# A change to a kernel

A Trainium2 kernel in raw Bass. Each change is traced through the code before it is run; then its result is given, and at the end why.

## The inputs

The reference program's inputs, by name, type and shape:

~~~text
x: float32 [4, 128, 128]
ctx_1024: float32 [4, 2048, 128]
mask_BxSxS2_bk1: bool [4, 128, 2048]
L0_xattn_Wq: float32 [128, 128]
L0_xattn_bq: float32 [128]
L0_xattn_Wk: float32 [128, 128]
L0_xattn_bk: float32 [128]
L0_xattn_Wv: float32 [128, 128]
L0_xattn_bv: float32 [128]
L0_xattn_Wo: float32 [128, 128]
L0_xattn_bo: float32 [128]
L0_attn_rms_w: float32 [128]
L0_attn_in_proj_w: float32 [128, 800]
L0_attn_in_proj_b: float32 [800]
L0_attn_conv_w: float32 [256, 4]
L0_attn_conv_b: float32 [256]
L0_attn_gate_w: float32 [256, 112]
L0_attn_gate_b: float32 [112]
L0_attn_log_dt_scale: float32 [16]
L0_attn_Q_w: float32 [256, 256]
L0_attn_readout_w: float32 [32, 256]
L0_attn_out_w: float32 [256, 128]
L0_attn_gn_w: float32 [256]
L0_attn_gn_b: float32 [256]
L0_attn_D_param: float32 [256]
L0_ffn_kernel: float32 [128, 128]
L0_ffn_bias: float32 [128]
L0_ffn_a: float32 [128, 16]
L0_ffn_b: float32 [16, 128]
~~~

## The kernel

This version passes the check below. Parts that the changes do not touch are left out, as marked.

~~~python
from contextlib import ExitStack
import concourse.bass as bass
from concourse import mybir
ALU = mybir.AluOpType
ACT = mybir.ActivationFunctionType
F32 = mybir.dt.float32
BF16 = mybir.dt.bfloat16
U8 = mybir.dt.uint8
U16 = mybir.dt.uint16
I32 = mybir.dt.int32
AX = mybir.AxisListType
P = 128
NB = 4
S = 128
DM = 128
NK = 2048
H = 16
DH = DM // H
BLK = 512
KT = BLK // P
TOK = NB * S
DI = 256
HD = DI // H
C = 4
NC = S // C
NPAIR = C * (C - 1) // 2
BIG = 1.0e30
SCALE = float(DH) ** -0.5
EPS_LN = 1e-5
EPS_RMS = 1e-6
GN = 16
LN2 = 0.6931471805599453
ONES_PAIR = 1.0 + 0x3F80 / 2.0 ** 23
NBLK = NK // BLK
UNITS = 2 * KT
ALL_MASKED = NB * (NK - BLK) // 2 * 0x0101
K_LEVEL = [0, 1, 2, 0, 1, 0]
Q_LEVEL = [0, 0, 0, 1, 1, 2]
NTERM = len(K_LEVEL)
MROW = NTERM * DH
VEC = {n: i for i, n in enumerate(
# ... lines 42 to 45 left out
NVEC = len(VEC)
def perceiver_kernel(nc, x, ctx_t, mask, wq, wk, wv, wo, vec, rows, ident, avg, heads, w_in, w_gate, w_q, w_read,
                     w_out, ffn_w, ffn_at, ffn_b, out):
    ctx = ExitStack()
    with ctx:
        def sb(name, shape, dt=F32):
            return ctx.enter_context(nc.sbuf_tensor(name, shape, dt))
        def pb(name, shape, dt=F32):
            return ctx.enter_context(nc.psum_tensor(name, shape, dt))
        def sem(name):
            return ctx.enter_context(nc.semaphore(name))
        scratch = nc.dram_tensor("scratch", [2 * DI + 2 * H + 9 * H, TOK], F32, kind="Internal").ap()
        ROW_K, ROW_Q, ROW_V, ROW_G = 0, DI, 2 * DI, 2 * DI + 2 * H
        ROW_N = ROW_G + 7 * H
        x_sb = sb("x_sb", [P, NB, DM])
        ctx_sb = sb("ctx_sb", [P, NB, BLK])
        mask_sb = sb("mask_sb", [P, NB, NK], U8)
# ... lines 63 to 99 left out
        q_stack = sb("q_stack", [P, H, TOK], BF16)
# ... lines 101 to 116 left out
        def chain_view(stack, half):
            flat = stack[:, :, :].rearrange("p h k -> p (h k)").bitcast(F32)
            return flat[:, 2048 * half:2048 * (half + 1)]
# ... lines 120 to 127 left out
        SLOT = C + 1
        NS = (NC + 1) * SLOT
# ... lines 130 to 132 left out
        def carve(n):
            at[0] += n
            return flat2[:, at[0] - n:at[0]]
# ... lines 136 to 179 left out
        T = dict(zip(names, room))
        ab, ee, uu, lnu, corr, sp = (pair(v_flat, 3 + i) for i in range(6))
# ... lines 182 to 207 left out
        some_open = sb("some_open", [P, 1])
        go_general = sb("go_general", [1, 1], I32)
# ... lines 210 to 217 left out
        SA = [pb(f"SA{i}", [P, BLK]) for i in range(2)]
        SB = [pb(f"SB{i}", [P, 2, BLK]) for i in range(2)]
        MI = pb("MI", [P, BLK])
        OT = pb("OT", [P, BLK])
        s_x, s_vec, s_id, s_wq, s_wk, s_wv, s_wo, s_rows = (sem(n) for n in (
            "s_x", "s_vec", "s_id", "s_wq", "s_wk", "s_wv", "s_wo", "s_rows"))
        s_ctx = [sem(f"s_ctx{i}") for i in range(2)]
        s_mask = sem("s_mask")
        s_mask_rest = sem("s_mask_rest")
# ... lines 227 to 231 left out
        ot_zeroed = sem("ot_zeroed")
# ... lines 233 to 245 left out
        k_done = sem("k_done")
        k_copied = sem("k_copied")
        k_split_done = sem("k_split_done")
        k_stacked = [sem(f"k_stacked{b}") for b in range(NB)]
        v_done = sem("v_done")
        v_copied = sem("v_copied")
        score_done = sem("score_done")
        max_done = sem("max_done")
        mneg_done = sem("mneg_done")
        mT_done = sem("mT_done")
        mT_copied = sem("mT_copied")
        m_stacked = sem("m_stacked")
        unit_scored = sem("unit_scored")
        unit_exp = sem("unit_exp")
        unit_pv = sem("unit_pv")
        o_copied = sem("o_copied")
        oT_done = sem("oT_done")
        attn_done = sem("attn_done")
        aT_done = sem("aT_done")
        aT_copied = sem("aT_copied")
        wo_done = sem("wo_done")
        x1_done = sem("x1_done")
        stored = sem("stored")
        act_done = sem("act_done")
        xb_done = sem("xb_done")
# ... lines 271 to 327 left out
        count_done = sem("count_done")
        flag_done = sem("flag_done")
# ... lines 330 to 353 left out
        rq_done = sem("rq_done")
        turn_done = sem("turn_done")
        chunks_done = sem("chunks_done")
        pool_retrieved = sem("pool_retrieved")
        norms_summed = sem("norms_summed")
        g_masked = sem("g_masked")
        g_fade_arg = sem("g_fade_arg")
        g_fade = sem("g_fade")
        g_merged = sem("g_merged")
        g_step = sem("g_step")
        dve_post = sem("dve_post")
        PRE = H // 2
        AHEAD_UNITS = 6
        def heads_of_unit(n):
            first = H + 2 * n + min(n, AHEAD_UNITS)
            return [h for h in range(first, first + (3 if n < AHEAD_UNITS else 2)) if h < NB * H]
        def col(name, n=P):
            return vec_sb[0:n, VEC[name]:VEC[name] + 1]
        kc = chunked(k_ch, C)
        qc = chunked(q_ch, C)
        g1 = pair_tmp[:, 0:HD * NC * 3].rearrange("p (d c j) -> p d c j", d=HD, j=3)
        inner_c = chunked(inner, C)
        tot = [tot_buf[:, NC * 2 * i:NC * 2 * (i + 1)].rearrange("p (a c) -> p a c", a=2) for i in range(2)]
        FIRST_CHUNKS = 8
        DVE_CHUNKS = 4
        POOL_CHUNKS = [(0, 8), (8, 8), (16, 8), (24, NC - DVE_CHUNKS - 24)]
        def retrieve(eng, run, settle, c0, n):
            cs = slice(c0, c0 + n)
# ... lines 382 to 397 left out
        def _(sp):
            sp.dma_start(x_sb[:, :, :], x.rearrange("b s d -> s b d")).then_inc(s_x, 16)
            sp.dma_start(wk_sb[:, :], wk).then_inc(s_wk, 16)
            sp.dma_start(ctx_sb[:, 0, :], ctx_t[0, :, NK - BLK:NK]).then_inc(s_ctx[0], 16)
            sp.dma_start(wq_sb[:, :], wq).then_inc(s_wq, 16)
            sp.dma_start(ctx_sb[:, 1:NB, :], ctx_t[1:NB, :, NK - BLK:NK].rearrange("b d k -> d b k")).then_inc(s_ctx[1], 16)
            sp.dma_start(wv_sb[:, :], wv).then_inc(s_wv, 16)
            sp.dma_start(rows_sb[:, :, :], rows).then_inc(s_rows, 16)
            sp.dma_start(wo_sb[:, :], wo).then_inc(s_wo, 16)
            for b in range(NB):
                sp.wait_ge(k_split_done, b + 1)
                sp.wait_ge(kst_filled if b else kst0_filled, b or 3)
                for t in range(NTERM):
                    sp.dma_start(k_stack[b][DH * t:DH * (t + 1), :, :], k_split[:, b, K_LEVEL[t], :])\
                      .then_inc(k_stacked[b], 16)
                if b == 0:
                    sp.wait_ge(q_split_done, 1)
                    sp.wait_ge(qst_filled, 1)
                    for t in range(NTERM // 2):
                        sp.dma_start(q_stack[DH * t:DH * (t + 1), :, :], q_split[:, Q_LEVEL[t], :]).then_inc(q_stacked_lo, 16)
                    sp.dma_start(mask_sb[:, :, 0:NK - BLK], mask.rearrange("b q k -> q b k")[:, :, 0:NK - BLK])\
                        .then_inc(s_mask_rest, 16)
            sp.wait_ge(flag_done, 1)
            with sp.If(sp.value_load(go_general[0:1, 0:1]) != 0):
                for b in range(NB):
                    sp.wait_ge(k_stacked[b], 16 * NTERM)
                sp.wait_ge(mask_ready, NB)
                with sp.Fori(0, NB) as b:
                    with sp.Fori(0, NBLK) as k:
                        n = b * NBLK + k
                        sp.wait_ge(g_merged, n + 1)
                        sp.dma_start(ctx_sb[:, 0, :], ctx_t[bass.ds(b, 1), :, bass.ds(k * BLK, BLK)]
                                     .rearrange("o d k -> d (o k)")).then_inc(g_ctx, 16)
                        sp.dma_start(mask_sb[:, 0, 0:BLK], mask[bass.ds(b, 1), :, bass.ds(k * BLK, BLK)]
# ... lines 432 to 436 left out
                        sp.wait_ge(mT_copied, n + 2)
                        sp.dma_start(q_cur[MROW:MROW + 3, :, :], m_t[:, 0, :]).then_inc(m_stacked, 16)
            with sp.Else():
                sp.nop()
            sp.nop()
            sp.wait_ge(x1_done, 1)
            for dst, src in ((w_in_sb[:, :], w_in), (w_gate_sb[:, :, :], w_gate), (w_q_sb[:, :, :], w_q),
                             (w_rd[:, :, :], w_read[0]), (w_rs[:, :, :], w_read[1]), (w_out_sb[:, :, :], w_out),
                             (fw_sb[:, :], ffn_w), (fat_sb[:, :], ffn_at), (fb_sb[:, :], ffn_b), (avg_sb[:, :], avg), (heads_sb[:, :, :], heads)):
                sp.dma_start(dst, src).then_inc(s_late, 16)
            sp.wait_ge(kp_copied, 2)
            sp.dma_start(scratch[ROW_K:ROW_K + DI, :].rearrange("(i p) t -> p i t", i=2), kq_rows[:, 0:2, :])\
# ... lines 449 to 492 left out
        def _(pool):
            pool.memset(q_stack[:, :, :].bitcast(F32), 0.0).then_inc(qst_filled, 1)
            pool.memset(v_ones[:, :, :, :, DH:DH + 1], 1.0).then_inc(v_ones_set, 1)
            pool.memset(k_stack[1][:, :, :].bitcast(F32), ONES_PAIR).then_inc(kst_filled, 1)
# ... lines 497 to 515 left out
            G = nc.gpsimd
# ... lines 517 to 523 left out
            for i in range(2):
                pool.wait_ge(kp_copied, i + 1)
                G.tensor_tensor(squares[:, i, :], kq_rows[:, i, :], kq_rows[:, i, :], ALU.mult).then_inc(squared, 1)
            pool.tensor_scalar(w_rs[:, :, :], w_rs[:, :, :], col("sgn"), 1.0, ALU.mult, ALU.mult).then_inc(wrs_done, 1)
            pool.wait_ge(k_loaded, 32)
            G.tensor_tensor(g1[:, :, :, 0:2], kc[:, :, :, 2:4], kc[:, :, :, 1:2].to_broadcast([P, HD, NC, 2]), ALU.mult)\
# ... lines 530 to 536 left out
            def run(ins):
                pool_n[0] += 1
                ins.then_inc(pool_done, 1)
            def settle():
                pool.wait_ge(pool_done, pool_n[0])
            def twist(re, im, dst, src, by, p0, p1):
                run(G.tensor_tensor(p0, src, by[0], ALU.mult))
                run(G.tensor_tensor(p1, src, by[1], ALU.mult))
                settle()
                run(G.tensor_tensor(re(dst), re(p0), im(p1), ALU.subtract))
                run(G.tensor_tensor(im(dst), im(p0), re(p1), ALU.add))
# ... lines 548 to 551 left out
            for r, off in enumerate((1, 2)):
                X, Y = inside[r % 2], inside[1 - r % 2]
# ... lines 554 to 563 left out
            while off < NC:
                X, Y = tot[r % 2], tot[1 - r % 2]
# ... lines 566 to 585 left out
            def product(dst, x0, x1_):
                run(G.tensor_tensor(T[dst][:, :], T[x0][:, :], T[x1_][:, :], ALU.mult))
                settle()
# ... lines 589 to 614 left out
        def _(act):
# ... lines 616 to 619 left out
            act.wait_ge(ln_var, 1)
            nc.scalar.activation(lnv[:, :], mv[:, :, 1], ACT.Ln, bias=col("eps_ln")).then_inc(act_done, 1)
            act.wait_ge(act_done, 1)
            nc.scalar.activation(rstd[:, :], lnv[:, :], ACT.Exp, scale=-0.5).then_inc(ln_rstd, 1)
            def k_evac(b):
                act.wait_ge(k_done, b + 1)
                src = SB[b // 2][:, b % 2, :]
                nc.scalar.activation(k_f[:, b, :], src, ACT.Identity, bias=col("bk")).then_inc(k_copied, 1)
                nc.scalar.activation(k_split[:, b, 0, :], src, ACT.Identity, bias=col("bk")).then_inc(k_copied, 1)
            act.wait_ge(xnT_done, 1)
            nc.scalar.activation(xn_t[:, :], MI[:, :], ACT.Copy).then_inc(xnT_copied, 1)
            k_evac(0)
            act.wait_ge(q_done, 1)
            nc.scalar.activation(q_f[:, :], SA[0][:, :], ACT.Identity, bias=col("bq")).then_inc(q_copied, 1)
            nc.scalar.activation(q_split[:, 0, :], SA[0][:, :], ACT.Identity, bias=col("bq")).then_inc(q_copied, 1)
            k_evac(1)
            mask_q = mask.rearrange("b q k -> q b k")
            act.dma_start(mask_sb[:, :, NK - BLK:NK], mask_q[:, :, NK - BLK:NK]).then_inc(s_mask, 16)
            k_evac(2)
            k_evac(3)
            def v_evac(b):
                act.wait_ge(v_done, b + 1)
                nc.scalar.activation(v_ones[:, b, :, :, 0:DH],
                                     SB[b // 2][:, b % 2, :].rearrange("p (t h d) -> p t h d", t=KT, h=H), ACT.Copy)\
                    .then_inc(v_copied, 1)
            act.wait_ge(v_ones_set, 1)
            for b in range(NB):
                v_evac(b)
            def m_evac(b, part=None):
                act.wait_ge(mT_done, b + 2 if b else part + 1)
                rows_ = 3 * H if b else 24
                nc.scalar.activation(m_t[0:rows_, b if part != 1 else NB, :], MI[0:rows_, 0:S // 2].bitcast(BF16), ACT.Copy)\
                    .then_inc(mT_copied, 1)
            def m_stack(b, part, src):
                act.dma_start(q_stack[MROW:MROW + 3, 8 * part:8 * part + 8, S * b:S * (b + 1)], src).then_inc(m_stacked, 16)
            act.wait_ge(s_mask_rest, 16)
            nc.scalar.activation(probs_flat.bitcast(BF16)[:, 0:NB * (NK - BLK) // 2].rearrange("p (b k) -> p b k", b=NB),
                                 mask_sb[:, :, 0:NK - BLK].bitcast(U16), ACT.Copy, accum_out=mask_sum[:, :])\
                .then_inc(sum_done, 1)
            def general_block(n):
                act.wait_ge(g_kproj, n + 1)
                for dst in (k_f[:, 0, :], k_split[:, 0, 0, :]):
                    nc.scalar.activation(dst, SB[0][:, 0, :], ACT.Identity, bias=col("bk")).then_inc(g_kcopied, 1)
                act.wait_ge(g_fade_arg, n + 1)
                nc.scalar.activation(fade[:, :], fade_arg[:, :], ACT.Exp, scale=SCALE).then_inc(g_fade, 1)
                act.wait_ge(mT_done, n + 2)
                nc.scalar.activation(m_t[:, 0, :], MI[0:3 * H, 0:S], ACT.Copy).then_inc(mT_copied, 1)
                for u in range(UNITS):
                    act.wait_ge(unit_scored, n * UNITS + u + 1)
                    if u >= 2:
                        act.wait_ge(unit_pv, n * UNITS + u - 1)
                    nc.scalar.activation(probs[:, u % 2, :, :],
                                         SB[u % 2][:, :, :].rearrange("p a (c s) -> p (a c) s", c=4),
                                         ACT.Exp, scale=SCALE).then_inc(unit_exp, 1)
                act.wait_ge(unit_pv, n * UNITS + UNITS)
                nc.scalar.activation(o_sb[:, 0, :], OT[:, :], ACT.Copy).then_inc(o_copied, 1)
            m_evac(0, 0)
            act.wait_ge(flag_done, 1)
            with act.If(act.value_load(go_general[0:1, 0:1]) != 0):
                with act.Fori(0, NB) as b:
# ... lines 680 to 683 left out
            with act.Else():
                act.wait_ge(mT_copied, 1)
                m_stack(0, 0, m_t[0:24, 0, :])
                for n in range(8 * NB):
# ... lines 688 to 691 left out
                    nc.scalar.activation(probs[:, n % 3, :, :], SB[n % 2][:, :, :].rearrange("p a (c s) -> p (a c) s", c=4),
                                         ACT.Exp, scale=SCALE).then_inc(unit_exp, 1)
                    if u == 0 and b >= 1:
                        act.wait_ge(unit_pv, n)
                        nc.scalar.activation(o_sb[:, (b - 1) % 2, :], OT[:, :], ACT.Copy).then_inc(o_copied, 1)
                    if u == 2 and b >= 1:
                        act.wait_ge(aT_done, b)
                        nc.scalar.activation(attn_t[:, (b - 1) % 2, :], MI[:, 0:S], ACT.Copy).then_inc(aT_copied, 1)
                    if n == 1:
                        m_evac(0, 1)
                        act.wait_ge(mT_copied, 2)
                        m_stack(0, 1, m_t[0:24, NB, :])
                    if u == (5 if b else 6) and b + 1 < NB:
                        m_evac(b + 1)
                        act.wait_ge(mT_copied, b + 3)
                        for part in range(2):
                            m_stack(b + 1, part, m_t[24 * part:24 * part + 24, b + 1, :])
                act.wait_ge(unit_pv, 8 * NB)
                nc.scalar.activation(o_sb[:, (NB - 1) % 2, :], OT[:, :], ACT.Copy).then_inc(o_copied, 1)
                act.wait_ge(aT_done, NB)
                nc.scalar.activation(attn_t[:, (NB - 1) % 2, :], MI[:, 0:S], ACT.Copy).then_inc(aT_copied, 1)
            act.nop()
            def root_recip(dst, tmp, src, eps, ready, value, done, scale=1.0):
                act.wait_ge(ready, value)
                n = act_n[0] = act_n[0] + 1
                nc.scalar.activation(tmp, src, ACT.Ln, bias=eps, scale=scale).then_inc(act_done, 1)
                act.wait_ge(act_done, n)
                nc.scalar.activation(dst, tmp, ACT.Exp, scale=-0.5).then_inc(done, 1)
# ... lines 720 to 723 left out
            act.wait_ge(xnT_done, 2)
            nc.scalar.activation(xr_t[:, :], MI[:, :], ACT.Copy, scale=col("rms")).then_inc(xnT_copied, 1)
            act.wait_ge(pad_zeroed, 1)
            for i in range(2):
                act.wait_ge(xg_done, i + 1)
                nc.scalar.activation(xg[:, i, :, 3:], SB[0][:, i, :].rearrange("p (b t) -> p b t", b=NB), ACT.Identity,
                                     bias=col(f"xg_b{i}")).then_inc(xg_copied, 1)
            for i in range(2):
                act.wait_ge(kp_done, i + 1)
                nc.scalar.activation(kq_rows[:, i, :], SB[1][:, i, :], ACT.Identity, bias=col(f"k_b{i}")).then_inc(kp_copied, 1)
            act.wait_ge(vp_done, 1)
            nc.scalar.activation(v_rows, SA[0][0:2 * H, :], ACT.Identity, bias=col("v_b", 2 * H)).then_inc(vp_copied, 1)
            for i in range(2):
                act.wait_ge(conv_done, i + 1)
                nc.scalar.activation(sigc[:, i, :], conv[:, i, :], ACT.Sigmoid).then_inc(sigc_done, 1)
            for i in range(2):
                act.wait_ge(z_done, i + 1)
                nc.scalar.activation(sigz[:, i, :], (SA[1], OT)[i][:, :], ACT.Sigmoid, bias=col(f"z_b{i}"))\
                    .then_inc(sigz_done, 1)
            def root_of_norm(y, tmp, src):
                nc.scalar.activation(tmp, src, ACT.Ln, scale=2.0 ** 30, bias=col("norm_floor")).then_inc(act_done, 1)
                act_n[0] += 1
                act.wait_ge(act_done, act_n[0])
                return nc.scalar.activation(y, tmp, ACT.Exp, scale=-0.5, bias=col("root_back"))
            act.wait_ge(norms_summed, 1)
            nc.scalar.activation(knorm_rows, SB[1][0:H, 0, :], ACT.Copy).then_inc(norm_copied, 1)
            act.wait_ge(gate_done, 1)
            nc.scalar.activation(g_rows, MI[0:7 * H, :], ACT.Identity, bias=col("gate_b", 7 * H)).then_inc(gate_copied, 1)
            for i in range(2):
                act.wait_ge(qp_done, i + 1)
# ... lines 754 to 761 left out
            nc.scalar.activation(ee[:, :, :], ab[:, :, :], ACT.Exp, scale=-1.0).then_inc(exp_g, 1)
            nc.scalar.activation(elds[:, :], col("log_dt"), ACT.Exp).then_inc(exp_g, 1)
            act.wait_ge(knorm_loaded, 32)
            root_of_norm(T["nrm"][:, :], T["lnk"][:, :], T["nk"][:, :]).then_inc(kroot_done, 1)
# ... lines 766 to 804 left out
        def _(dve):
            count = [0]
            dve_done = dve_early
            def step(ins):
                count[0] += 1
                ins.then_inc(dve_done, 1)
            def link(ins):
                step(ins)
                dve.wait_ge(dve_done, count[0])
            def sharpen(y, x, tmp):
                dve.wait_ge(dve_done, count[0])
                link(nc.vector.tensor_tensor(tmp, x, y, ALU.mult))
                link(nc.vector.scalar_tensor_tensor(tmp, tmp, -0.5, y, ALU.mult, ALU.mult))
                link(nc.vector.scalar_tensor_tensor(y, tmp, 1.5, y, ALU.add, ALU.mult))
            nc.vector.memset(OT[:, :], 0.0).then_inc(ot_zeroed, 1)
            k0_filler = k_stack[0][:, :, :].rearrange("p h k -> p (h k)").bitcast(F32)
            nc.vector.memset(k0_filler[:, 0:1024], ONES_PAIR).then_inc(kst0_filled, 1)
# ... lines 822 to 840 left out
            def k_levels(b):
                dve.wait_ge(k_copied, 2 * b + 2)
                link(nc.vector.tensor_tensor(k_r[:, :], k_f[:, b, :], k_split[:, b, 0, :], ALU.subtract))
                link(nc.vector.tensor_copy(k_split[:, b, 1, :], k_r[:, :]))
                nc.vector.tensor_tensor(k_split[:, b, 2, :], k_r[:, :], k_split[:, b, 1, :], ALU.subtract)\
                    .then_inc(k_split_done, 1)
                dve.wait_ge(k_split_done, b + 1)
# ... lines 848 to 856 left out
            for b in range(1, NB):
                k_levels(b)
            def head_max(n):
                b, h = divmod(n, H)
                dve.wait_ge(score_done, n + 1)
                if h == 0:
                    dve.wait_ge(mask_ready, b + 1)
                if n >= 2:
                    dve.wait_ge(max_done, n - 1)
                nc.vector.tensor_tensor_reduce(junk[:, n % 2, :], SA[n % 2][:, :], mask_neg[:, b, :], 1.0, -3.0e38,
                                               ALU.add, ALU.max, mx[:, b, h:h + 1]).then_inc(max_done, 1)
            def negate_max(b, part=None):
                dve.wait_ge(max_done, H * b + (H if part is None else 8 * part + 8))
                f = slice(0, 2) if part is None else slice(part, part + 1)
                hs = slice(8 * f.start, 8 * f.stop)
                halves = lambda v: v[:, hs].rearrange("p (f h) -> p f h", h=8)
                level = [m_split[:, b, :].rearrange("p (f l h) -> p f l h", f=2, l=3)[:, f, i, :] for i in range(3)]
                link(nc.vector.tensor_scalar(mflag[:, hs], mx[:, b, hs], -0.5 * BIG, 2.0 * BIG, ALU.is_lt, ALU.mult))
                link(nc.vector.scalar_tensor_tensor(mneg[:, hs], mx[:, b, hs], -1.0, mflag[:, hs], ALU.mult, ALU.subtract))
                link(nc.vector.tensor_copy(level[0], halves(mneg)))
                link(nc.vector.tensor_tensor(halves(mrest), halves(mneg), level[0], ALU.subtract))
                link(nc.vector.tensor_copy(level[1], halves(mrest)))
                nc.vector.tensor_tensor(level[2], halves(mrest), level[1], ALU.subtract).then_inc(mneg_done, 1)
                dve.wait_ge(mneg_done, b + 2 if b else part + 1)
            def normalise(b):
                dve.wait_ge(oT_done, b + 1)
                o_v = MI[:, :].rearrange("p (h e) -> p h e", h=H)
                link(nc.vector.reciprocal(rden[:, :].rearrange("p (h e) -> p h e", e=1), o_v[:, :, DH:DH + 1]))
                link(nc.vector.tensor_tensor(attn[:, b % 2, :].rearrange("p (h d) -> p h d", h=H), o_v[:, :, 0:DH],
                                             rden[:, :].rearrange("p (h e) -> p h e", e=1).to_broadcast([P, H, DH]),
                                             ALU.mult))
                nc.vector.tensor_tensor(attn[:, b % 2, :], attn[:, b % 2, :], rows_sb[:, 0, :], ALU.add).then_inc(attn_done, 1)
            def residual(b):
                dve.wait_ge(wo_done, b + 1)
                dve.wait_ge(xb_done, NB)
                nc.vector.tensor_tensor(x1[:, b, :], MI[:, 0:DM], xb[:, b, :], ALU.add).then_inc(x1_done, 1)
            for h in range(4):
                head_max(h)
            dve.wait_ge(sum_done, 1)
            nc.vector.tensor_scalar(some_open[:, :], mask_sum[:, :], float(ALL_MASKED), None, ALU.is_lt).then_inc(open_done, 1)
            for h in range(4, 6):
                head_max(h)
            dve.wait_ge(count_done, 1)
            nc.vector.tensor_copy(go_general[:, :], MI[0:1, 0:1]).then_inc(flag_done, 1)
            for h in range(6, PRE):
                head_max(h)
            negate_max(0, 0)
            dve.wait_ge(s_rows, 16)
            V = nc.vector
            def general_block(n):
                dve.wait_ge(g_merged, n + 1)
                dve.wait_ge(g_kcopied, 2 * n + 2)
                g_n = n * 15
                V.tensor_tensor(k_r[:, :], k_f[:, 0, :], k_split[:, 0, 0, :], ALU.subtract).then_inc(g_step, 1)
                dve.wait_ge(g_step, g_n + 1)
                V.tensor_copy(k_split[:, 0, 1, :], k_r[:, :]).then_inc(g_step, 1)
                dve.wait_ge(g_step, g_n + 2)
                V.tensor_tensor(k_split[:, 0, 2, :], k_r[:, :], k_split[:, 0, 1, :], ALU.subtract).then_inc(g_ksplit, 1)
                dve.wait_ge(g_vproj, n + 1)
                V.tensor_tensor(v_ones[:, 0, :, :, 0:DH], MI[:, :].rearrange("p (t h d) -> p t h d", t=KT, h=H),
                                rows_sb[:, 0, :].rearrange("p (o h d) -> p o h d", o=1, h=H).to_broadcast([P, KT, H, DH]),
                                ALU.add).then_inc(g_vcopied, 1)
                dve.wait_ge(g_mask, 16 * n + 16)
                V.tensor_scalar(mask_neg[:, 0, :], mask_sb[:, 0, 0:BLK], -BIG, None, ALU.mult).then_inc(g_step, 1)
                V.tensor_scalar(mask_bf[:, 0, :], mask_sb[:, 0, 0:BLK], 1.0, None, ALU.mult).then_inc(g_maskset, 1)
                dve.wait_ge(g_step, g_n + 3)
                for h in range(H):
                    dve.wait_ge(score_done, n * H + (PRE + h + 1))
                    if h >= 2:
                        dve.wait_ge(max_done, n * H + (PRE + h - 1))
                    masked = probs_flat[:, BLK * (h % 2):BLK * (h % 2) + BLK]
                    V.tensor_tensor(masked, SA[h % 2][:, :], mask_neg[:, 0, :], ALU.add).then_inc(g_masked, 1)
                    dve.wait_ge(g_masked, n * H + h + 1)
                    V.tensor_reduce(m_blk[:, h:h + 1], masked, AX.X, ALU.max).then_inc(max_done, 1)
                dve.wait_ge(max_done, n * H + (H + PRE))
                V.tensor_tensor(m_new[:, :], m_blk[:, :], m_run[:, :], ALU.max).then_inc(g_step, 1)
                dve.wait_ge(g_step, g_n + 4)
                V.tensor_tensor(fade_arg[:, :], m_run[:, :], m_new[:, :], ALU.subtract).then_inc(g_fade_arg, 1)
                dve.wait_ge(g_fade_arg, n + 1)
                V.tensor_copy(m_run[:, :], m_new[:, :]).then_inc(g_step, 1)
                V.tensor_scalar(mflag[:, :], m_new[:, :], -0.5 * BIG, 2.0 * BIG, ALU.is_lt, ALU.mult).then_inc(g_step, 1)
                dve.wait_ge(g_step, g_n + 6)
                V.scalar_tensor_tensor(mneg[:, :], m_new[:, :], -1.0, mflag[:, :], ALU.mult, ALU.subtract).then_inc(g_step, 1)
                dve.wait_ge(g_step, g_n + 7)
                V.tensor_copy(m_split[:, 0, 0:H], mneg[:, :]).then_inc(g_step, 1)
                dve.wait_ge(g_step, g_n + 8)
                V.tensor_tensor(mrest[:, :], mneg[:, :], m_split[:, 0, 0:H], ALU.subtract).then_inc(g_step, 1)
                dve.wait_ge(g_step, g_n + 9)
                V.tensor_copy(m_split[:, 0, H:2 * H], mrest[:, :]).then_inc(g_step, 1)
                dve.wait_ge(g_step, g_n + 10)
                V.tensor_tensor(m_split[:, 0, 2 * H:3 * H], mrest[:, :], m_split[:, 0, H:2 * H], ALU.subtract).then_inc(mneg_done, 1)
                dve.wait_ge(g_fade, n + 1)
                V.tensor_tensor(o_run[:, :, :], o_run[:, :, :], fade[:, :].rearrange("p (h e) -> p h e", e=1)
                                .to_broadcast([P, H, DH + 1]), ALU.mult).then_inc(g_step, 1)
                dve.wait_ge(g_step, g_n + 11)
                dve.wait_ge(oT_done, n + 1)
                V.tensor_tensor(o_run[:, :, :], o_run[:, :, :], MI[:, :].rearrange("p (h e) -> p h e", h=H)[:, :, 0:DH + 1],
                                ALU.add).then_inc(g_step, 4)
                dve.wait_ge(g_step, g_n + 15)
                V.tensor_copy(m_blk[:, :], m_new[:, :]).then_inc(g_merged, 1)
            with dve.If(dve.value_load(go_general[0:1, 0:1]) != 0):
# ... lines 958 to 966 left out
                with dve.Fori(0, NB) as b:
                    V.tensor_copy(q_cur, q_stack[:, :, bass.ds(b * S, S)]).then_inc(g_q, 1)
                    V.tensor_copy(q_raw, q_stack[:, :, bass.ds(b * S, S)]).then_inc(g_q, 1)
                    with dve.Fori(0, NBLK) as k:
                        dve.wait_ge(g_q, 4 * b + 4)
# ... lines 972 to 976 left out
                                    rden[:, :].rearrange("p (h e) -> p h e", e=1).to_broadcast([P, H, DH]),
                                    ALU.mult).then_inc(attn_done, 1)
                    dve.wait_ge(wo_done, b + 1)
                    V.tensor_tensor(x1[:, bass.ds(b, 1), :].rearrange("p o d -> p (o d)"), MI[:, 0:DM],
                                    xb[:, bass.ds(b, 1), :].rearrange("p o d -> p (o d)"), ALU.add).then_inc(x1_done, 1)
                    dve.wait_ge(x1_done, b + 1)
                    V.memset(m_run[:, :], -3.0e38).then_inc(g_q, 1)
                    V.memset(o_run[:, :, :], 0.0).then_inc(g_q, 1)
            with dve.Else():
                for b in range(NB):
                    for u in range(8):
                        if b == 0 and u == 0:
                            for h in range(PRE, H):
                                head_max(h)
                            negate_max(0, 1)
                        for h in heads_of_unit(8 * b + u):
                            head_max(h)
                        if u == 1 and b >= 1:
                            normalise(b - 1)
                        if u == 3 and b >= 1:
                            residual(b - 1)
                        if b + 1 < NB and u == (4 if b else 5):
                            negate_max(b + 1)
                normalise(NB - 1)
                residual(NB - 1)
            dve.nop()
            count[0] = 0
            dve_done = dve_post
            def need(n):
                dve.wait_ge(dve_done, n)
            def run(ins):
                step(ins)
                return count[0]
            def moments(nth):
                for b in range(NB):
                    a = run(V.bn_stats(stats[:, b, :], x_src[:, b, :]))
                need(a)
                for b in range(NB):
                    a = V.bn_aggr(mv[:, b, :], stats[:, b, :])
                    if b < NB - 1:
                        step(a)
                a.then_inc(ln_var, 1)
                dve.wait_ge(ln_var, nth)
# ... lines 1020 to 1062 left out
            def tt(o, x0, x1_, op):
                return run(V.tensor_tensor(o, x0, x1_, op))
# ... lines 1065 to 1116 left out
            need(a)
            V.tensor_scalar(t("ratio"), t("t3"), 1.0e-16, 1.0, ALU.max, ALU.min).then_inc(ratio_done, 1)
            need(b_)
            V.tensor_tensor(t("nsq"), t("t2"), t("flag"), ALU.add).then_inc(nsq_done, 1)
# ... lines 1121 to 1284 left out
        def _(pe):
            def k_project(b):
                pe.wait_ge(s_ctx[min(b, 1)], 16)
                nc.tensor.matmul(SB[b // 2][:, b % 2, :], wk_sb[:, :], ctx_sb[:, b, :], start=True, stop=True)\
                    .then_inc(k_done, 1)
            def v_project(b, dst):
                for t in range(KT):
                    last = nc.tensor.matmul(dst[:, P * t:P * (t + 1)], ctx_sb[:, b, P * t:P * (t + 1)], wv_sb[:, :],
                                            start=True, stop=True)
                last.then_inc(v_done, 1)
# ... lines 1295 to 1308 left out
            for b in range(NB):
                pe.wait_ge(k_copied, 2 * b + 2)
                v_project(b, SB[b // 2][:, b % 2, :])
            def score(n):
                b, h = divmod(n, H)
                if h == 0:
                    pe.wait_ge(k_stacked[b], 16 * NTERM)
                if n == 0:
                    pe.wait_ge(q_stacked, 16 * (NTERM // 2))
                    pe.wait_ge(q_stacked_lo, 16 * (NTERM // 2))
                if n >= 2:
                    pe.wait_ge(max_done, n - 1)
                nc.tensor.matmul(SA[n % 2][:, :], q_stack[:, h, S * b:S * (b + 1)], k_stack[b][:, h, :],
                                 start=True, stop=True).then_inc(score_done, 1)
            def turn_max(b, part=None):
                pe.wait_ge(mneg_done, b + 2 if b else part + 1)
                if b >= 2:
                    pe.wait_ge(x1_done, b - 1)
                if b == 0:
                    pe.wait_ge(xnT_copied, 1)
                if b == 0 and part == 1:
                    pe.wait_ge(mT_copied, 1)
                columns = slice(0, 3 * H) if b else slice(24 * part, 24 * part + 24)
                rows_ = 3 * H if b else 24
                nc.tensor.transpose(MI[0:rows_, 0:S // 2].bitcast(BF16), m_split[:, b, columns], id_bf[:, :])\
                    .then_inc(mT_done, 1)
            def unit(n, todo):
                b, u = divmod(n, 8)
                half, t = divmod(u, KT)
                if n < 8 * NB:
                    if n < 2:
                        pe.wait_ge(v_copied, 2 * n + 2)
                    if u == 0:
                        pe.wait_ge(m_stacked, 32 * b + 32 if b else 16)
                        pe.wait_ge(mask_ready, b + 1)
                        pe.wait_ge(consts_ready, 4)
                    if n == KT:
                        pe.wait_ge(m_stacked, 32)
                    if n >= 2:
                        pe.wait_ge(unit_exp, n - 1)
                    for g in range(2):
                        for j in range(4):
                            h = 8 * half + 4 * g + j
                            nc.tensor.matmul(SB[n % 2][:, g, S * j:S * (j + 1)], k_stack[b][:, h, P * t:P * (t + 1)],
                                             q_stack[:, h, S * b:S * (b + 1)], start=(j == 0), stop=False,
                                             skip_group_check=True)
                        last = nc.tensor.matmul(SB[n % 2][:, g, :], mask_bf[:, b, P * t:P * (t + 1)],
                                                neg_id4[:, :, :].rearrange("p a s -> p (a s)"), start=False, stop=True,
                                                skip_group_check=True)
                        if g == 0 and u > 0 and todo:
                            score(todo[0])
                    last.then_inc(unit_scored, 1)
                if n >= 1:
                    b, u = divmod(n - 1, 8)
                    half, t = divmod(u, KT)
                    pe.wait_ge(unit_exp, n)
                    if u == 0:
                        if b == 0:
                            pe.wait_ge(ot_zeroed, 1)
                        else:
                            pe.wait_ge(o_copied, b)
                    for i in range(8):
                        h = 8 * half + i
                        g, j = divmod(h, 4)
                        last = nc.tensor.matmul(OT[32 * j:32 * j + DH + 1, S * g:S * (g + 1)], v_ones[:, b, t, h, :],
                                                probs[:, (n - 1) % 3, i, :], start=(t == 0 and g == 0),
                                                stop=(t == KT - 1), skip_group_check=True)
                    last.then_inc(unit_pv, 1)
                for h in todo[0 if n % 8 == 0 else 1:]:
                    score(h)
            def turn_out(b):
                pe.wait_ge(o_copied, b + 1)
                if b >= 1:
                    pe.wait_ge(x1_done, b)
                pe.wait_ge(mT_copied, b + 2)
                for g in range(4):
                    last = nc.tensor.transpose(MI[:, S * g:S * (g + 1)], o_sb[:, b % 2, S * g:S * (g + 1)], id_sb[:, :])
                last.then_inc(oT_done, 1)
            def turn_attn(b):
                pe.wait_ge(attn_done, b + 1)
                nc.tensor.transpose(MI[:, 0:S], attn[:, b % 2, :], id_sb[:, :]).then_inc(aT_done, 1)
            def project_out(b):
                pe.wait_ge(aT_copied, b + 1)
                pe.wait_ge(s_wo, 16)
                nc.tensor.matmul(MI[:, 0:DM], attn_t[:, b % 2, :], wo_sb[:, :], start=True, stop=True).then_inc(wo_done, 1)
            MM = nc.tensor.matmul
            for h in range(6):
                score(h)
            pe.wait_ge(open_done, 1)
            MM(MI[0:1, 0:1], some_open[:, :], col("one"), start=True, stop=True).then_inc(count_done, 1)
            for h in range(6, PRE):
                score(h)
            pe.wait_ge(flag_done, 1)
            turn_max(0, 0)
            def general_block(n):
                pe.wait_ge(g_ctx, 16 * n + 16)
                MM(SB[0][:, 0, :], wk_sb[:, :], ctx_sb[:, 0, :], start=True, stop=True).then_inc(g_kproj, 1)
                for t in range(KT):
                    last = MM(MI[:, P * t:P * (t + 1)], ctx_sb[:, 0, P * t:P * (t + 1)], wv_sb[:, :], start=True, stop=True)
                last.then_inc(g_vproj, 1)
                pe.wait_ge(g_kstacked, n * (16 * NTERM) + 16 * NTERM)
                for h in range(H):
                    if h >= 2:
                        pe.wait_ge(max_done, n * H + (PRE + h - 1))
                    MM(SA[h % 2][:, :], q_raw[:, h, :], k_stack[0][:, h, :], start=True, stop=True).then_inc(score_done, 1)
                pe.wait_ge(mneg_done, n + 2)
                pe.wait_ge(g_vcopied, n + 1)
                MM(MI[0:3 * H, 0:S], m_split[:, 0, :], id_bf[:, :], start=True, stop=True).then_inc(mT_done, 1)
                pe.wait_ge(m_stacked, 16 * n + 16)
                pe.wait_ge(g_maskset, n + 1)
                def values(u):
                    t, half = divmod(u, 2)
                    pe.wait_ge(unit_exp, n * UNITS + u + 1)
                    for i in range(8):
                        g, j = divmod(8 * half + i, 4)
                        last = MM(OT[32 * j:32 * j + DH + 1, S * g:S * (g + 1)], v_ones[:, 0, t, 8 * half + i, :],
                                  probs[:, u % 2, i, :], start=(t == 0 and g == 0), stop=(t == KT - 1),
                                  skip_group_check=True)
                    last.then_inc(unit_pv, 1)
                for u in range(UNITS):
                    t, half = divmod(u, 2)
                    if u >= 2:
                        pe.wait_ge(unit_exp, n * UNITS + u - 1)
                    for g in range(2):
                        for j in range(4):
                            h = 8 * half + 4 * g + j
                            MM(SB[u % 2][:, g, S * j:S * (j + 1)], k_stack[0][:, h, P * t:P * (t + 1)], q_cur[:, h, :],
                               start=(j == 0), stop=False, skip_group_check=True)
                        last = MM(SB[u % 2][:, g, :], mask_bf[:, 0, P * t:P * (t + 1)],
                                  neg_id4[:, :, :].rearrange("p a s -> p (a s)"), start=False, stop=True,
                                  skip_group_check=True)
                    last.then_inc(unit_scored, 1)
                    if u >= 1:
                        values(u - 1)
                values(UNITS - 1)
                pe.wait_ge(o_copied, n + 1)
                for g in range(4):
                    last = nc.tensor.transpose(MI[:, S * g:S * (g + 1)], o_sb[:, 0, S * g:S * (g + 1)], id_sb[:, :])
                last.then_inc(oT_done, 1)
            pe.wait_ge(flag_done, 1)
            with pe.If(pe.value_load(go_general[0:1, 0:1]) != 0):
                pe.wait_ge(v_copied, NB)
                pe.wait_ge(mT_copied, 1)
                pe.wait_ge(max_done, PRE)
                pe.wait_ge(ot_zeroed, 1)
                pe.wait_ge(consts_ready, 4)
                pe.wait_ge(s_wo, 16)
                with pe.Fori(0, NB) as b:
                    with pe.Fori(0, NBLK) as k:
                        pe.wait_ge(g_q, 4 * b + 4)
                        general_block(b * NBLK + k)
                    pe.wait_ge(attn_done, 2 * b + 2)
                    nc.tensor.transpose(MI[:, 0:S], attn[:, 0, :], id_sb[:, :]).then_inc(aT_done, 1)
                    pe.wait_ge(aT_copied, b + 1)
                    MM(MI[:, 0:DM], attn_t[:, 0, :], wo_sb[:, :], start=True, stop=True).then_inc(wo_done, 1)
            with pe.Else():
                for b in range(NB):
                    for u in range(8):
                        n = 8 * b + u
                        if n == 0:
                            for h in range(PRE, H):
                                score(h)
                        unit(n, heads_of_unit(n))
                        if n == 1:
                            turn_max(0, 1)
                        if b >= 1:
                            if u == 0:
                                turn_out(b - 1)
                            if u == 2:
                                turn_attn(b - 1)
                            if u == 3:
                                project_out(b - 1)
                        if b + 1 < NB and u == (5 if b else 6):
                            turn_max(b + 1)
                unit(8 * NB, [])
                turn_out(NB - 1)
                turn_attn(NB - 1)
                project_out(NB - 1)
            pe.nop()
            pe.wait_ge(x1_done, NB)
            for b in range(NB):
                pe.wait_ge(xn_ready, NB + b + 1)
                last = nc.tensor.transpose(MI[:, S * b:S * (b + 1)], xr[:, b, :], id_sb[:, :])
            last.then_inc(xnT_done, 1)
            pe.wait_ge(s_late, 176)
            pe.wait_ge(xnT_copied, 2)
            for i in range(2):
                MM(SB[0][:, i, :], w_in_sb[:, DI + P * i:DI + P * (i + 1)], xr_t[:, :], start=True, stop=True).then_inc(xg_done, 1)
            for i in range(2):
                MM(SB[1][:, i, :], w_in_sb[:, 2 * DI + P * i:2 * DI + P * (i + 1)], xr_t[:, :], start=True, stop=True)\
                    .then_inc(kp_done, 1)
            MM(SA[0][0:2 * H, :], w_in_sb[:, 3 * DI:3 * DI + 2 * H], xr_t[:, :], start=True, stop=True).then_inc(vp_done, 1)
            MM(SA[1][:, :], w_in_sb[:, 0:P], xr_t[:, :], start=True, stop=True).then_inc(z_done, 1)
            MM(OT[:, :], w_in_sb[:, P:2 * P], xr_t[:, :], start=True, stop=True).then_inc(z_done, 1)
            pe.wait_ge(kp_copied, 2)
            MM(SB[1][:, 1, 0:DM], fat_sb[:, :], fb_sb[:, :], start=True, stop=True).then_inc(ab_mm_done, 1)
            for i in range(2):
                pe.wait_ge(squared, 0 + i + 1)
# ... lines 1507 to 1532 left out
            pe.wait_ge(gate_copied, 1)
            MM(MI[:, 0:8], avg_sb[:, :], gmv[:, :, 0], start=True, stop=True).then_inc(gm_done, 1)
            pe.wait_ge(gdv_done, 1)
            MM(MI[:, 8:16], avg_sb[:, :], gdv[:, :], start=True, stop=True).then_inc(gv_done, 1)
            for i in range(2):
                pe.wait_ge(y2_done, i + 1)
# ... lines 1539 to 1550 left out
INPUTS = ["x", "ctx_t", "mask", "wq", "wk", "wv", "wo", "vec", "rows", "ident", "avg", "heads", "w_in", "w_gate", "w_q",
          "w_read", "w_out", "ffn_w", "ffn_at", "ffn_b"]
def kernel(**inputs):
# ... lines 1554 to 1559 left out
    def put(name, v):
        cols[name][:v.shape[0], 0] = v
# ... lines 1562 to 1578 left out
    put("log_dt", np.tile(a["L0_attn_log_dt_scale"], 8))
    put("freq", np.tile((f32(1.0) / f32(10000.0) ** (np.arange(H, dtype=f32) / f32(H))).astype(f32), 8))
# ... lines 1581 to 1615 left out
    aps = [nc.dram_tensor(f"in_{k}", v.shape, mybir.dt.from_np(v.dtype), kind="ExternalInput").ap()
           for k, v in arrays.items()]
    out = nc.dram_tensor("out", (NB, S, DM), F32, kind="ExternalOutput").ap()
# ... lines 1619 to 1622 left out
~~~

## The check

Each version is built for the chip and then run in the instruction-level simulator with its race detector on. The run must end, and the outputs must be finite and agree with the reference within bounds. A version can fail by a data race, a semaphore race, a deadlock, NaN or inf, wrong values, a read of memory that it has not written, or a refusal by the build. The simulator fills memory that was never written with NaN and refuses most reads of bytes that still belong to an earlier tile.

## Change 1, to the kernel above

~~~diff
--- before.py
+++ after.py
@@ -255,6 +255,7 @@
         mT_done = sem("mT_done")
         mT_copied = sem("mT_copied")
         m_stacked = sem("m_stacked")
+        m_stacked_hi = sem("m_stacked_hi")
         unit_scored = sem("unit_scored")
         unit_exp = sem("unit_exp")
         unit_pv = sem("unit_pv")
@@ -363,10 +364,15 @@
         g_step = sem("g_step")
         dve_post = sem("dve_post")
         PRE = H // 2
-        AHEAD_UNITS = 6
+        FIRST = 13
+        AHEAD_UNITS = 4
         def heads_of_unit(n):
-            first = H + 2 * n + min(n, AHEAD_UNITS)
-            return [h for h in range(first, first + (3 if n < AHEAD_UNITS else 2)) if h < NB * H]
+            if n == 0:
+                return range(FIRST, H)
+            if n <= AHEAD_UNITS:
+                return range(H + 4 * (n - 1), H + 4 * n)
+            first = H + 4 * AHEAD_UNITS + 2 * (n - AHEAD_UNITS - 1)
+            return range(min(first, NB * H), min(first + 2, NB * H))
         def col(name, n=P):
             return vec_sb[0:n, VEC[name]:VEC[name] + 1]
         kc = chunked(k_ch, C)
@@ -415,8 +421,6 @@
                     sp.wait_ge(qst_filled, 1)
                     for t in range(NTERM // 2):
                         sp.dma_start(q_stack[DH * t:DH * (t + 1), :, :], q_split[:, Q_LEVEL[t], :]).then_inc(q_stacked_lo, 16)
-                    sp.dma_start(mask_sb[:, :, 0:NK - BLK], mask.rearrange("b q k -> q b k")[:, :, 0:NK - BLK])\
-                        .then_inc(s_mask_rest, 16)
             sp.wait_ge(flag_done, 1)
             with sp.If(sp.value_load(go_general[0:1, 0:1]) != 0):
                 for b in range(NB):
@@ -635,6 +639,7 @@
             k_evac(1)
             mask_q = mask.rearrange("b q k -> q b k")
             act.dma_start(mask_sb[:, :, NK - BLK:NK], mask_q[:, :, NK - BLK:NK]).then_inc(s_mask, 16)
+            act.dma_start(mask_sb[:, :, 0:NK - BLK], mask_q[:, :, 0:NK - BLK]).then_inc(s_mask_rest, 16)
             k_evac(2)
             k_evac(3)
             def v_evac(b):
@@ -651,7 +656,8 @@
                 nc.scalar.activation(m_t[0:rows_, b if part != 1 else NB, :], MI[0:rows_, 0:S // 2].bitcast(BF16), ACT.Copy)\
                     .then_inc(mT_copied, 1)
             def m_stack(b, part, src):
-                act.dma_start(q_stack[MROW:MROW + 3, 8 * part:8 * part + 8, S * b:S * (b + 1)], src).then_inc(m_stacked, 16)
+                act.dma_start(q_stack[MROW:MROW + 3, 8 * part:8 * part + 8, S * b:S * (b + 1)], src)\
+                    .then_inc(m_stacked_hi if part else m_stacked, 16)
             act.wait_ge(s_mask_rest, 16)
             nc.scalar.activation(probs_flat.bitcast(BF16)[:, 0:NB * (NK - BLK) // 2].rearrange("p (b k) -> p b k", b=NB),
                                  mask_sb[:, :, 0:NK - BLK].bitcast(U16), ACT.Copy, accum_out=mask_sum[:, :])\
@@ -701,7 +707,7 @@
                         m_evac(0, 1)
                         act.wait_ge(mT_copied, 2)
                         m_stack(0, 1, m_t[0:24, NB, :])
-                    if u == (5 if b else 6) and b + 1 < NB:
+                    if u == 5 and b + 1 < NB:
                         m_evac(b + 1)
                         act.wait_ge(mT_copied, b + 3)
                         for part in range(2):
@@ -890,17 +896,14 @@
                 dve.wait_ge(wo_done, b + 1)
                 dve.wait_ge(xb_done, NB)
                 nc.vector.tensor_tensor(x1[:, b, :], MI[:, 0:DM], xb[:, b, :], ALU.add).then_inc(x1_done, 1)
-            for h in range(4):
+            for h in range(PRE - 1):
                 head_max(h)
             dve.wait_ge(sum_done, 1)
             nc.vector.tensor_scalar(some_open[:, :], mask_sum[:, :], float(ALL_MASKED), None, ALU.is_lt).then_inc(open_done, 1)
-            for h in range(4, 6):
-                head_max(h)
+            head_max(PRE - 1)
+            negate_max(0, 0)
             dve.wait_ge(count_done, 1)
-            nc.vector.tensor_copy(go_general[:, :], MI[0:1, 0:1]).then_inc(flag_done, 1)
-            for h in range(6, PRE):
-                head_max(h)
-            negate_max(0, 0)
+            nc.vector.tensor_copy(go_general[:, :], OT[0:1, 0:1]).then_inc(flag_done, 1)
             dve.wait_ge(s_rows, 16)
             V = nc.vector
             def general_block(n):
@@ -986,16 +989,17 @@
                 for b in range(NB):
                     for u in range(8):
                         if b == 0 and u == 0:
-                            for h in range(PRE, H):
+                            for h in range(PRE, FIRST):
                                 head_max(h)
-                            negate_max(0, 1)
                         for h in heads_of_unit(8 * b + u):
                             head_max(h)
+                        if b == 0 and u == 0:
+                            negate_max(0, 1)
                         if u == 1 and b >= 1:
                             normalise(b - 1)
                         if u == 3 and b >= 1:
                             residual(b - 1)
-                        if b + 1 < NB and u == (4 if b else 5):
+                        if b + 1 < NB and u == 4:
                             negate_max(b + 1)
                 normalise(NB - 1)
                 residual(NB - 1)
@@ -1339,11 +1343,11 @@
                     if n < 2:
                         pe.wait_ge(v_copied, 2 * n + 2)
                     if u == 0:
-                        pe.wait_ge(m_stacked, 32 * b + 32 if b else 16)
+                        pe.wait_ge(m_stacked, 16 * b + 16)
                         pe.wait_ge(mask_ready, b + 1)
                         pe.wait_ge(consts_ready, 4)
-                    if n == KT:
-                        pe.wait_ge(m_stacked, 32)
+                    if u == KT:
+                        pe.wait_ge(m_stacked_hi, 16 * b + 16)
                     if n >= 2:
                         pe.wait_ge(unit_exp, n - 1)
                     for g in range(2):
@@ -1373,8 +1377,10 @@
                         last = nc.tensor.matmul(OT[32 * j:32 * j + DH + 1, S * g:S * (g + 1)], v_ones[:, b, t, h, :],
                                                 probs[:, (n - 1) % 3, i, :], start=(t == 0 and g == 0),
                                                 stop=(t == KT - 1), skip_group_check=True)
+                        if i == 3 and n % 8 and len(todo) > 2:
+                            score(todo[1])
                     last.then_inc(unit_pv, 1)
-                for h in todo[0 if n % 8 == 0 else 1:]:
+                for h in todo[0 if n % 8 == 0 else 1 + (len(todo) > 2):]:
                     score(h)
             def turn_out(b):
                 pe.wait_ge(o_copied, b + 1)
@@ -1392,13 +1398,11 @@
                 pe.wait_ge(s_wo, 16)
                 nc.tensor.matmul(MI[:, 0:DM], attn_t[:, b % 2, :], wo_sb[:, :], start=True, stop=True).then_inc(wo_done, 1)
             MM = nc.tensor.matmul
-            for h in range(6):
+            for h in range(PRE):
                 score(h)
+            pe.wait_ge(ot_zeroed, 1)
             pe.wait_ge(open_done, 1)
-            MM(MI[0:1, 0:1], some_open[:, :], col("one"), start=True, stop=True).then_inc(count_done, 1)
-            for h in range(6, PRE):
-                score(h)
-            pe.wait_ge(flag_done, 1)
+            MM(OT[0:1, 0:1], some_open[:, :], col("one"), start=True, stop=True).then_inc(count_done, 1)
             turn_max(0, 0)
             def general_block(n):
                 pe.wait_ge(g_ctx, 16 * n + 16)
@@ -1466,7 +1470,7 @@
                     for u in range(8):
                         n = 8 * b + u
                         if n == 0:
-                            for h in range(PRE, H):
+                            for h in range(PRE, FIRST):
                                 score(h)
                         unit(n, heads_of_unit(n))
                         if n == 1:
@@ -1478,7 +1482,7 @@
                                 turn_attn(b - 1)
                             if u == 3:
                                 project_out(b - 1)
-                        if b + 1 < NB and u == (5 if b else 6):
+                        if b + 1 < NB and u == 5:
                             turn_max(b + 1)
                 unit(8 * NB, [])
                 turn_out(NB - 1)
~~~

### Trace

1. Hunks in order.
- New semaphore `m_stacked_hi`.
- `heads_of_unit` rewritten, `FIRST = 13`, `AHEAD_UNITS = 4`.
- The `s_mask_rest` DMA leaves SP and is issued on ACT after the `s_mask` DMA.
- `m_stack` part 1 increments `m_stacked_hi`.
- ACT `m_evac(b + 1)` now at u == 5 for every b.
- DVE prologue: heads 0..6, `some_open`, head 7, `negate_max(0, 0)`, then `go_general` read from `OT[0:1, 0:1]`.
- DVE Else: heads 8..12, unit heads, `negate_max(0, 1)`; `negate_max(b + 1)` at u == 4.
- PE `unit`: new `m_stacked` and `m_stacked_hi` counts; `score(todo[1])` inside the PV loop; new tail slice.
- PE prologue: count matmul into OT, `ot_zeroed` wait added, `flag_done` wait before `turn_max(0, 0)` removed.
- PE Else: heads 8..12; `turn_max(b + 1)` at u == 5.

2. Head schedule. n=0: 13..15. n=1..4: 16..19, 20..23, 24..27, 28..31. For n≥5, first = 32 + 2(n−5): n=5 gives 32,33; n=12 gives 46,47; n=20 gives 62,63; n≥21 is empty. Every head 0..63 appears once, ascending. `negate_max(b + 1)` at n = 4, 12, 20 waits `max_done` 32, 48, 64, each reached by the heads issued just before it in the same unit. `negate_max(0, 1)` needs 16, reached after head 15.

3. PE order of `score` within a unit. n=0: `u > 0` false, `n % 8` is 0, tail from 0: 13,14,15. n=1..4: `todo[0]` at g == 0, `todo[1]` at i == 3, tail from 2. n=5..7: length 2, `todo[0]`, tail from 1. n=8, 16: tail from 0. The order stays ascending, so `score_done` = n+1 still names head n. `score` writes SA, a different bank from OT and SB, so its `start=True` clears no bits of the open PV group. `last` is local to `unit` and is reassigned for i = 4..7 before `then_inc(unit_pv, 1)`.

4. `m_stacked` counts. Part 0 of batch b gives 16(b+1), matching the wait at u == 0; part 1 likewise on `m_stacked_hi` at u == KT = 4, where heads 8..15 begin. Can two DMAs on one semaphore be in flight? The Trainium skill, "DMA: Bandwidth & Descriptors", warns that a shared count can fill from a later DMA. `m_stack(b + 1, ·)` is issued after `m_evac(b + 1)`, which waits `mT_done` b+3 from `turn_max(b + 1)`, placed on PE after `unit(8b+5)`, hence after both waits for batch b (n = 8b and 8b+4). One DMA per semaphore is outstanding at each wait. The general path uses only `m_stacked` at 16n+16 from SP, and no `m_stack` runs there.

5. Does `score` read `q_stack` columns while an `m_stack` DMA writes them? `score(n)` reads all partitions of `q_stack[:, h, S*b:S*(b+1)]`. `m_stack(0, 0)` writes heads 0..7 of batch 0; those scores completed before `mneg_done` 1 through `max_done` 8. Scores 8..15 read other head slices. `m_stack(0, 1)` follows `mT_done` 2, `mneg_done` 2, `max_done` 16. `m_stack(1, ·)` follows `max_done` 32; scores running then are heads ≥ 32, batch 2 columns. The chains hold for b = 2, 3 with 48 and 64.

6. The count in OT. Writer before: `memset(OT...)` with `ot_zeroed`, now waited on by PE. Reader: DVE after `count_done` 1; PSUM fp32 to int32 copy is the same operand form in another bank. Next writer of OT: the PV matmuls, which come after `pe.wait_ge(flag_done, 1)` before `pe.If`; that wait remains. The leftover count in element [0,0]: h=0, t=0 has g == 0, `start=True`, output partitions 0..8, so it is overwritten. Per the Trainium skill, "PSUM — Partial Sum Buffer", that flag clears the bits for the bank's quadrant 0, so the bit set on column 0 by the count matmul is cleared too. Partitions 9..31 keep the memset zeros.

7. Removed `flag_done` wait before `turn_max(0, 0)`. It guarded the DVE read of `MI[0:1, 0:1]`, which now is in OT. The transpose into MI still waits `mneg_done` 1 and `xnT_copied` 1; no printed access to MI lies between.

8. Prologue liveness. PE scores 0..7 need `max_done` up to 6; DVE does heads 0..6 without the mask sum. DVE waits `sum_done`: ACT passes `v_evac` 0..3 (needs `v_done`, issued by PE before scoring), then `s_mask_rest` from its own earlier DMA. `open_done` follows; head 7 needs `score_done` 8, already issued; `negate_max(0, 0)` gives `mneg_done` 1; PE's count matmul needs only `open_done`; `flag_done` follows. ACT `m_evac(0, 0)` waits `mT_done` 1, which no longer depends on the flag. No cycle. The moved DMA writes columns 0..1535, disjoint from the `s_mask` DMA, and its only printed reader waits `s_mask_rest` 16. The `value_load` of `go_general` on DVE now follows its copy with only the `s_rows` wait between; lines 958 to 966 are left out, and the printed DVE code has no `flag_done` wait.

9. That last point needs testing. Before, `head_max(6)`, `head_max(7)` and `negate_max(0, 0)` stood between the copy into `go_general` and `dve.value_load(go_general[0:1, 0:1])`. `negate_max` contains `link` waits on `dve_done` and `dve.wait_ge(mneg_done, 1)`, each met by completion of a later instruction on the DVE's in-order queue. Now the sequence is: `tensor_copy(go_general...)` with `then_inc(flag_done, 1)`, `dve.wait_ge(s_rows, 16)`, `V = nc.vector`, a `def`, then `with dve.If(dve.value_load(go_general...))`. Lines 906 to 957 are all printed; the omitted lines start inside the If. `s_rows` comes from an early SP DMA and says nothing about the copy. SP, ACT and PE each run `wait_ge(flag_done, 1)` before their load; DVE does not. The Trainium skill, "VectorE: DVE Perf Modes", states that a same-engine read after write without a semaphore can read stale data. The write to `go_general` and the load are unordered, on every schedule.

10. Remaining Else liveness, briefly. `turn_max(0, 1)` after `unit(1)` needs `mneg_done` 2, given after head 15, scored in unit 0. Score 18 in unit 1 needs `max_done` 17, head 16, which DVE reaches after `negate_max(0, 1)` with no PE dependence. ACT `m_evac(0, 1)` at n == 1 waits on the end of `unit(1)`, which needs only `unit_exp` 1. `turn_max(1)` after `unit(5)` needs `unit_exp` 5 and `mneg_done` 3; ACT waits `mT_done` 3 only after exp 5. MI reuse by `turn_max(1)`: `m_evac(0, 1)` precedes exp 2 on ACT, and `unit(4)` waited `m_stacked_hi` 16, which follows `mT_copied` 2. Ordered.

11. Weighing. Schedules, semaphore counts and the OT move close. One fault stands: the DVE load of `go_general` lost the completion waits that separated it from the DVE copy, and it is met at the branch on every run. It could surface as a read of unwritten memory, but the write is in flight and unordered, so the forecast is a data race on `go_general`.

Verdict before the run: it fails with a data race (chance of passing: 17 in 100).

### Result

The version failed with a data race.

~~~text
RaceCondition: Single-core race (core 0)
READ(go_general) without proper synchronization with prior op WRITE(go_general) which is DVE instruction #64, but this READ is only synchronized with DVE instructions through #63.
Prior Instruction I-874 : DVE TensorCopy wait:S[count_done]>=1 out=[dt.int32@go_general_set:[[1, 1], [1, 1]]] in=[dt.float32@OT_set:[[512, 1], [1, 1]]]  update:S[flag_done]++1
Current Instruction I-877 : DVE TensorLoad wait:S[s_rows]>=16 out=[R[DVE_tmp_load_go_general_876]] in=[dt.int32@go_general_set:[[1, 1], [1, 1]]] 
~~~

## Trying a fix

Step 9 found this fault. DVE instruction #64 is I-874, the TensorCopy whose completion raises `flag_done`; I-877, the TensorLoad behind `dve.value_load(go_general[0:1, 0:1])`, waits only for `s_rows` >= 16 and is synchronized with DVE only through #63. The load needs `flag_done` >= 1.

~~~diff
--- before.py
+++ after.py
@@ -958,4 +958,5 @@
                 dve.wait_ge(g_step, g_n + 15)
                 V.tensor_copy(m_blk[:, :], m_new[:, :]).then_inc(g_merged, 1)
+            dve.wait_ge(flag_done, 1)
             with dve.If(dve.value_load(go_general[0:1, 0:1]) != 0):
                 dve.wait_ge(q_stacked, 16 * (NTERM // 2))
~~~

`flag_done` is raised once, by the copy itself, so count 1 orders the DVE load after the write, as on SP, ACT and PE. The copy depends on nothing behind the new wait, so no cycle arises and no count changes. A second fault in the new score order, the count in OT or the split `m_stacked` could have been hidden; steps 2 to 6 and 10 find those ordered. A pass is likely. Chance of passing: 88 in 100.

The patched version passed the check.

The run confirms that the added wait, on the copy's own increment, closes the race, and no second fault showed in the simulator; the patched version was not run on a chip. The patch cures the fault and keeps the whole change. It gives up no overlap that was safe, since the load has to follow the copy. The run does not prove any hunk of the change alone.

## Why change 1 failed

The rule: a read needs a wait or an explicit drain that covers the prior write, on the same engine included. The page that step 9 names agrees: same-engine reads after a write without a semaphore were measured stale on trn2, in the forms tried there.

Before the change, the `link` waits and the `mneg_done` wait in `negate_max(0, 0)` came after the copy and covered it.

A chip would likely be harmed too, since a stale flag can send DVE down a different branch from the other engines; that page measured datapath reads, not a register load, and this is not run.

The trace in hindsight. Step 9 decided it; the message settles step 11's doubt: a race, not an unwritten read.

False, none changing the outcome:
- Step 8, count matmul "needs only `open_done`": it also waits `ot_zeroed` 1.
- Step 10, head 16 "with no PE dependence": it waits `score_done` 17, from `score(16)` earlier in `unit(1)`.
- Step 10, `unit(1)` "needs only `unit_exp` 1": also `v_copied` 4, `ot_zeroed` 1, `k_stacked[1]` 96 (in `score(16)`) and `max_done` up to 18.

Step 10's ACT liveness rested on left-out lines before the Exp; the patched version ended in the simulator.

To carry over. When a change in raw Bass alters what stands between an engine's write and its own later read of the same bytes, a `value_load` included, check that a wait or an explicit drain between them still covers the write. The wait may count the write's own increment, that of a later compute instruction on the engine's in-order queue, or that of another engine which had itself waited for one of these. Waits of a block that used to stand in between may have been the only cover.
